# A change to a kernel

A Trainium2 kernel in raw Bass. Each change is traced through the code before it is run; then its result is given, and at the end why.

## The inputs

From the reference program:

~~~python
kernel_name = 'mk_seq_postln_d1_jaxref_r2_db3043'
_drawn_inputs = setup_inputs
def setup_inputs(seed: int=0):
    np.random.seed(seed)
    _w = jnp.asarray
    def _L0_attn_setup():
        import jax, jax.numpy as jnp
        import numpy as np
        import math
        D_MODEL = 512
        NHEAD = 16
        M = 128
        D_K = D_MODEL // NHEAD
        EPS = 1e-06
        def create_orf(key, d_k, m):
            k1, k2 = jax.random.split(key)
            n_blocks = math.ceil(m / d_k)
            blocks = jax.random.normal(k1, (n_blocks, d_k, d_k), dtype=jnp.float32)
            q, _ = jnp.linalg.qr(blocks)
            scale = jnp.linalg.norm(jax.random.normal(k2, (m, d_k), dtype=jnp.float32), axis=1)
            return scale[:, None] * q.reshape(-1, d_k)[:m]
        def feature_map(x, orf):
            m, d_k = orf.shape
            proj = x @ orf.T / d_k ** 0.25
            norm = jnp.sum(x * x, axis=-1, keepdims=True) / (2.0 * math.sqrt(d_k))
            return (jnp.exp(proj - norm) + EPS) / math.sqrt(m)
        key = jax.random.key(seed)
        ks = jax.random.split(key, 10)
        s = 1.0 / math.sqrt(D_MODEL)
        inp = {'x': jax.random.normal(ks[0], (4, 2048, D_MODEL), dtype=jnp.float32)}
        names = ['q', 'k', 'v', 'o']
        for i, n in enumerate(names):
            inp[f'W{n}'] = jax.random.uniform(ks[1 + 2 * i], (D_MODEL, D_MODEL), dtype=jnp.float32, minval=-s, maxval=s)
            inp[f'b{n}'] = jax.random.uniform(ks[2 + 2 * i], (D_MODEL,), dtype=jnp.float32, minval=-s, maxval=s)
        inp['orf'] = create_orf(ks[9], D_K, M)
        return inp
    _L0_attn_in = _L0_attn_setup()
    def _L0_ffn_setup():
        import jax, jax.numpy as jnp
        import numpy as np
        EPS = 1e-05
        @jax.custom_vjp
        def ste_quantize(w):
            scale = jnp.maximum(jnp.mean(jnp.abs(w)), EPS)
            return jnp.clip(jnp.round(w / scale), -1.0, 1.0)
        def _ste_fwd(w):
            return (ste_quantize(w), None)
        def _ste_bwd(_, g):
            return (g,)
        ste_quantize.defvjp(_ste_fwd, _ste_bwd)
        key = jax.random.key(seed)
        k1, k2 = jax.random.split(key)
        x = jax.random.normal(k1, (8, 4096, 512), dtype=jnp.float32)
        weight = jax.random.normal(k2, (512, 512), dtype=jnp.float32) * 0.02
        return {'x': x, 'weight': weight}
    _L0_ffn_in = _L0_ffn_setup()
    _d = {'L0_attn_x': _L0_attn_in['x'], 'L0_attn_Wq': _L0_attn_in['Wq'], 'L0_attn_bq': _L0_attn_in['bq'], 'L0_attn_Wk': _L0_attn_in['Wk'], 'L0_attn_bk': _L0_attn_in['bk'], 'L0_attn_Wv': _L0_attn_in['Wv'], 'L0_attn_bv': _L0_attn_in['bv'], 'L0_attn_Wo': _L0_attn_in['Wo'], 'L0_attn_bo': _L0_attn_in['bo'], 'L0_attn_orf': _L0_attn_in['orf'], 'L0_ffn_weight': _L0_ffn_in['weight']}
    _x0 = _d['L0_attn_x']
    _d['L0_attn_x'] = jax.random.normal(jax.random.fold_in(jax.random.key(seed), 1), (8, 1024, 512), dtype=_x0.dtype)
    del _x0
    return _d
def setup_inputs(seed=0):
    import zlib
    import numpy as np
    out = dict(_drawn_inputs(seed))
    spreads = {}
    factors = {}
    for name, (base, spread) in spreads.items():
        noise = np.random.default_rng([zlib.crc32(name.encode()), seed]).standard_normal(out[name].shape)
        drawn = base * np.exp(spread * noise) if base else spread * noise
        out[name] = jnp.asarray(drawn.astype(out[name].dtype))
    for name, factor in factors.items():
        out[name] = (out[name] * factor).astype(out[name].dtype)
    return out
~~~

## The kernel

This version passes the check below. Parts that the changes do not touch are left out, as marked.

~~~python
import math
from contextlib import ExitStack
import concourse.bass as bass
from concourse import mybir
F32, F32R = mybir.dt.float32, mybir.dt.float32r
ACT, ALU = mybir.ActivationFunctionType, mybir.AluOpType
B, L, D, H, DH, M = 8, 1024, 512, 16, 32, 128
P = 128
KT = D // P
TT = L // P
HG = 4
NG = H // HG
NU = 2 * NG
HALF = L // 2
EPS, LN_EPS, W_EPS = 1e-6, 1e-5, 1e-5
C_EXP = DH ** -0.25
A_SQ = math.sqrt(1.0 / (2.0 * math.sqrt(DH)) / C_EXP)
QK = 3 * DH + 2
WARM = 24
KK = 2 * DH + 4
def sums_on_pe(b, g):
    return b + 1 == B and g + 1 == NG
def is_key(u):
    return u % 2 == 0
def unit_stages(b, u):
    g = u // 2
    def later(k):
        n = NU * b + u + k
        return (n // NU, n % NU) if n < NU * B else None
    def project(unit, h, part):
        return [("P", *unit, h, part)] if unit else []
    def take(kind, unit, h):
        return [(kind, *unit, h)] if unit else []
    def f(*tiles):
        return [("F", b, u, n) for n in tiles]
    def xt(*tiles):
        return [("XT", b + 1, t) for t in tiles] if b + 1 < B else []
# ... lines 38 to 92 left out
def last_output_stages(b):
    def o(t, *chunks):
        return [("OK", b, t, k) for k in chunks or range(KT)]
    g = NG - 1
    seq = o(3) + [("R", b, g, 1, 0), ("AG", b, g, 1, 0), ("YT", b, 0), ("LN", b, 3), ("Y", b, 1)]
    seq += [("A", b, 5)] + o(4, 0, 1, 2) + [("YT", b, 1), ("FF", b, 0), ("R", b, g, 1, 1), ("AG", b, g, 1, 1), ("Y", b, 2)]
    seq += [("A", b, 6), ("A", b, 7)]
    for t in range(4, TT):
        seq += o(t, 3) + [("LN", b, t)] + (o(t + 1, 0, 1, 2) if t + 1 < TT else []) + [("YT", b, t - 2), ("ST", b, t - 4), ("Y", b, t - 1), ("FF", b, t - 3)]
    seq += [("YT", b, TT - 2), ("ST", b, TT - 4), ("Y", b, TT - 1), ("FF", b, TT - 3), ("YT", b, TT - 1), ("FF", b, TT - 2)]
    return seq + [("ST", b, TT - 3), ("FF", b, TT - 1), ("ST", b, TT - 2), ("ST", b, TT - 1)]
# ... lines 104 to 107 left out
    def v(t):
        return [("V", b + 1, t)]
# ... lines 110 to 120 left out
def projected(u, h):
    return [("P", 0, u, h, 0), ("P", 0, u, h, 1), ("S", 0, u, h), ("L", 0, u, h), ("Q", 0, u, h)]
def first(kind, *tiles):
    return [(kind, 0, t) for t in tiles]
PROLOGUE = [("W", 0, 0, 0), ("W", 0, 0, 1)] + first("XT", 0) + [("W", 0, 0, 2), ("W", 0, 0, 3)] + first("LW", 1)
# ... lines 126 to 131 left out
SCHEDULE = list(PROLOGUE)
# ... lines 133 to 136 left out
RING = {"V": (0, 1), "P": (0, 1), "O": (0, 1), "FF": (0, 1), "F": (2, 3, 4), "YT": (2, 3, 4)}
def ring(stage):
    if stage[0] == "OK":
        return (0, 1) if stage[2] < 2 else (0, 1, 2, 3, 4)
    if stage[0] in ("YT", "FF") and stage[1] + 1 == B:
        return (0, 1, 2, 3, 4)
    return RING.get(stage[0])
def bank_uses(seq):
    at = {stage: n for n, stage in enumerate(seq)}
    last = [(-1, None)] * 5
# ... lines 147 to 165 left out
def attention_kernel(nc, x, xt, wq, wk, wv, wo, wff, bias, bo, orf, out):
# ... lines 167 to 170 left out
    with ctx:
        def sb(name, shape, dt=F32):
            return ctx.enter_context(nc.sbuf_tensor(name, shape, dt))
        def sem(name):
            return ctx.enter_context(nc.semaphore(name))
        XH, XL = sb("x_hi", [P, KT, L], F32R), sb("x_lo", [P, KT, L], F32R)
        VA = sb("values_then_attention", [P, TT, D])
        ST = sb("stacks", [P, 2, 4 * L], F32R)
        WH = {w: sb(f"W{w}_hi", [P, KT, D], F32R) for w in "qkvo"}
        WL = {w: sb(f"W{w}_lo", [P, KT, D], F32R) for w in "qkvo"}
        WT3 = sb("W_ternary", [P, KT, D], F32R)
        EH, EL = sb("unit_hi", [P, 2, L], F32R), sb("unit_lo", [P, 2, L], F32R)
        SQ = sb("squares", [P, L])
        FE = sb("features", [P, 8, HG, M + 1])
        XR, X4 = sb("rows", [P, 4, D]), sb("fifth_x", [P, D])
        BO = sb("out_bias", [P, D])
        ident = sb("ident", [P, P])
        WQS = sb("orf_query", [P, HG, M], F32R)
        MA = sb("orf_key_a", [P, 2 * M], F32R)
        MB = sb("orf_key_b", [P, 2, 2 * M], F32R)
        ones = sb("ones", [P, P])
        KVS = sb("kv_ksum", [P, 2, 2 * P])
        KVT = sb("kv_ksum_t", [P, 2 * P])
        TQ, NT = sb("squares_turned", [P, HALF]), sb("norms_turned", [P, DH])
        NN = sb("norm_rows", [P, 2, 2, DH], F32R)
        DR = sb("den", [P, 2, HALF])
        DT = sb("dens_turned", [P, 16 * (DH + 2)])
        cols = sb("cols", [P, 128])
        def col(a, n=1):
            return cols[:, a:a + n]
        BC, ABC, BVC = col(0, NU), col(NU, NU), col(2 * NU, KT)
        EPSL, EXPO, EV = col(21), col(22), col(23)
        NSUM = col(96, DH)
        SC, HS, NHS = col(25), col(26), col(27)
        RSUM, CC, WSUM = col(28, 2 * NG), col(36, 2 * NG), col(44, KT)
# ... lines 206 to 208 left out
        def ln(kind, t, a, n=1):
            return stats[:, kind, t % 4, a:a + n]
        PS = [ctx.enter_context(nc.psum_tensor(f"ps{i}", [P, 512], F32)) for i in range(8)]
        ND, DN = PS[5:7], PS[7]
        class Signal:
            def __init__(self, name, per, credit=0, step=1):
                self.sem, self.per, self.credit, self.step = sem(name), per, credit, step
            def nth(self, batch, k):
                return (self.credit + k + batch * self.per) * self.step
# ... lines 218 to 221 left out
        a_xhi, a_v, a_p = Signal("x_hi_ready", TT), Signal("v_ready", TT), Signal("unit_hi_sq_ready", 4 * NU)
        a_exp, a_kc = Signal("features_ready", 8 * NU), Signal("kv_copied", 3 * NG)
        a_c = Signal("eps_sums_ready", 2 * NG)
        a_ahi = Signal("a_hi_ready", TT)
        a_y, a_yhi, a_out = Signal("y_ready", TT), Signal("y_hi_ready", TT), Signal("out_ready", TT)
        v_xlo, v_plo, v_n = Signal("x_lo_ready", 4, 4), Signal("unit_lo_ready", 2 * NU), Signal("norms_ready", 3 * NU, 2)
        v_sq, v_ns = Signal("squares_read", 2 * NU, 2), Signal("squares_summed", 2 * NU, 2)
# ... lines 229 to 232 left out
        v_alo, v_ylo = Signal("a_lo_ready", TT, TT), Signal("y_lo_ready", TT, 2)
# ... lines 234 to 242 left out
        def x_split(b, t):
            if b == 0:
                return v_xlo.sem, t + 1
            return (v_xlo.sem, v_xlo.nth(b, t + 1)) if t < 4 else (g_xlo.sem, g_xlo.nth(b - 1, t - 3))
        KEY_LIFTS, QUERY_LIFTS = 10, 12
        lifted = [Signal("keys_lifted", NG * KEY_LIFTS, 1, 16), Signal("queries_lifted", NG * QUERY_LIFTS, 1, 16)]
        KEY_NORMS, QUERY_NORMS = 4, 2
        n_lifted = [Signal("norms_lifted_even", NG * KEY_NORMS, 0, 16), Signal("norms_lifted_odd", NG * QUERY_NORMS, 0, 16)]
        def unit_lifted(eng, b, u):
            sig, count = lifted[u % 2], (KEY_LIFTS if is_key(u) else QUERY_LIFTS) * (u // 2 + 1)
            eng.wait_ge(sig.sem, sig.nth(b, count))
        def norms_lifted(eng, b, u):
            sig = n_lifted[u % 2]
            if b or u >= 0:
                eng.wait_ge(sig.sem, sig.nth(b, (KEY_NORMS if is_key(u) else QUERY_NORMS) * (u // 2 + 1)))
        s_ld, s_k, s_act, s_pool = (sem(n) for n in ("setup_loaded", "setup_consts", "setup_w_hi", "setup_ones"))
        s_wlo, s_chain, s_cols, s_orf = (sem(n) for n in ("setup_w_lo", "setup_chain", "setup_columns", "setup_orf"))
# ... lines 260 to 269 left out
        rounded = WT3[:, 0, 0:M]
        masks = KVS[:, 0:2, :].rearrange("p a (b m) -> p (a b) m", m=M)
        def x_stage(b, t):
            flat = (X4[:, :] if t == 4 else XR[:, t % 5, :]) if b else VA[:, t, :]
            return flat.rearrange("p (k c) -> p k c", k=KT)
        def normed(b, t):
            return XR[:, t % 4, :] if b + 1 < B else VA[:, t, :]
        last_hi, last_lo = (X[:, :, :].rearrange("p k (s d) -> p (k s) d", d=D) for X in (XH, XL))
        def group_tokens(g, at):
            t0, n = (4 * at[0], 4) if len(at) == 1 else (4 * at[0] + 2 * at[1], 2)
            return slice(t0, t0 + n), slice(P * g, P * (g + 1))
        def turned_rows(b, t):
            if b + 1 < B:
                return ST[:, 1, 2048:2560], ST[:, 1, 2560:3072]
            return last_hi[:, t, :], last_lo[:, t, :]
        def x_rows(t):
            return XR[:, t, :].rearrange("p (a m) -> p a m", a=HG) if t < 4 else FE[:, t - 4, :, 0:M]
# ... lines 287 to 299 left out
        BANKING = bank_uses(SCHEDULE)
        def steps():
            for stage, (bank, old) in zip(SCHEDULE, BANKING):
                ps = None if bank is None else PS[bank]
                yield stage[0], stage[1], stage[2:], ps, old
        block = ctx.enter_context(nc.Block())
        @block.sync
        def _(sp):
            def by_chunk(w):
                return w.rearrange("p (k o) -> p k o", k=KT)
            def load_x(b, t):
                sp.dma_start(x_stage(b, t), xt_tiles[b, t]).then_inc(d_xl[t].sem, 16)
# ... lines 312 to 323 left out
            def wait(semaphore, value):
                sp.wait_ge(semaphore, value)
                sp.sem_inc(s_pin, 1)
            def load_rows(b, t):
                sp.dma_start(x_rows(t), x_tiles[b, t].rearrange("p (a m) -> p a m", a=HG)).then_inc(d_xr[t].sem, 16)
            for kind, b, at, _, _ in steps():
# ... lines 330 to 350 left out
                elif kind == "LR":
# ... lines 352 to 354 left out
                    elif b + 1 < B:
                        wait(*x_split(b + 1, t + 5 if t < 3 else t))
                    else:
                        wait(d_st[t].sem, d_st[t].nth(b, 0))
                    load_rows(b, t)
                elif kind == "LIFT":
                    u = at[0]
                    slot = ST[:, u % 2, :].bitcast(F32)
                    hi, lo, sig = EH[:, u % 2, :].bitcast(F32), EL[:, u % 2, :].bitcast(F32), lifted[u % 2]
                    wait(t_f.sem, t_f.nth(b, 8 * (u - 1)))
                    wait(a_p.sem, a_p.nth(b, 4 * u + 3))
                    if u == 1:
                        wait(v_plo.sem, v_plo.nth(b, 2 * u + 2))
                        for h in (3, 0, 1, 2):
                            if h == 0:
                                wait(t_o.sem, t_o.nth(b, 0))
                            elif h == 2:
                                wait(t_ff.sem, t_ff.nth(b, 0))
                            c = slice(L * h, L * (h + 1))
                            for r, src in ((0, hi), (2 * DH, hi), (DH, lo)):
                                sp.dma_start(slot[r:r + DH, c], src[DH * h:DH * (h + 1), :]).then_inc(sig.sem, 16)
                        continue
                    for h in range(HG):
                        src = hi[DH * h:DH * (h + 1), :]
                        if is_key(u):
                            r, c = 2 * DH * (h % 2), L * (h // 2)
                            sp.dma_start(slot[r:r + DH, c:c + L], src).then_inc(sig.sem, 16)
                        else:
                            sp.dma_start(slot[0:DH, L * h:L * (h + 1)], src).then_inc(sig.sem, 16)
                            sp.dma_start(slot[2 * DH:3 * DH, L * h:L * (h + 1)], src).then_inc(sig.sem, 16)
                    if is_key(u):
                        for p in range(2):
                            sp.dma_start(slot[0:2 * DH, L * (2 + p):L * (3 + p)],
                                         hi[2 * DH * p:2 * DH * (p + 1), :]).then_inc(sig.sem, 16)
                    wait(v_plo.sem, v_plo.nth(b, 2 * u + 2))
                    for h in range(HG):
                        r, c = (2 * DH * (h % 2) + DH, L * (h // 2)) if is_key(u) else (DH, L * h)
                        sp.dma_start(slot[r:r + DH, c:c + L], lo[DH * h:DH * (h + 1), :]).then_inc(sig.sem, 16)
        @block.gpsimd
        def _(pool):
            filled = [1]
            def fill_where(t, base, pattern, cm, fill):
                pool.wait_ge(s_k, filled[0])
                filled[0] += 1
                nc.gpsimd.affine_select(out=t, in_=t, compare_op=ALU.not_equal, fill=fill, base=base,
                                        pattern=pattern, channel_multiplier=cm).then_inc(s_k, 1)
            nc.gpsimd.memset(ones[:, :], 1.0).then_inc(s_ones, 1)
            nc.gpsimd.memset(ident[:, :], 0.0)
            nc.gpsimd.memset(KVS[:, 0:2, :], 0.0)
            nc.gpsimd.memset(EXPO, -0.5)
            nc.gpsimd.memset(EPSL, EPS * L)
            for t in (WQS, MA, MB):
                last = nc.gpsimd.memset(t[:].bitcast(F32), 0.0)
            last.then_inc(s_k, 1)
            fill_where(ident[:, :], 0, [[-1, P]], 1, 1.0)
            k_rows = masks[2 * DH:KK].rearrange("p (a b) m -> p a b m", a=2)
            fill_where(k_rows, 0, [[0, 2], [-1, 2], [0, M]], 1, -1.0)
            fill_where(k_rows, -2, [[0, 2], [-1, 2], [0, M]], 1, -1.0)
            nc.gpsimd.memset(masks[3 * DH:QK], -1.0).then_inc(s_k, 1)
            pool.wait_ge(s_wlo, 12)
            nc.gpsimd.memset(FE[:, :, :, M:M + 1], 1.0).then_inc(s_pool, 1)
            def layer_scale(k, b, t):
                sig, n = g_ln[k], 3 * t
                pool.wait_ge(v_ln[k].sem, v_ln[k].nth(b, 3 * t + 3))
                nc.gpsimd.tensor_scalar(ln(k, t, 8), ln(k, t, 7), LN_EPS, None, ALU.add).then_inc(sig.sem, 1)
                pool.wait_ge(sig.sem, sig.nth(b, n + 1))
                nc.gpsimd.tensor_tensor(ln(k, t, 10), ln(k, t, 8), EXPO, ALU.pow).then_inc(sig.sem, 1)
                pool.wait_ge(sig.sem, sig.nth(b, n + 2))
                nc.gpsimd.tensor_scalar(ln(k, t, 11), ln(k, t, 6), ln(k, t, 10), -1.0, ALU.mult, ALU.mult).then_inc(sig.sem, 1)
            def wait(semaphore, value):
                pool.wait_ge(semaphore, value)
                pool.sem_inc(s_pin, 1)
            def lift_norms(b, u):
                slot = ST[:, u % 2, :].bitcast(F32)
                wait(t_f.sem, t_f.nth(b, 8 * (u - 1)))
                if u == 1:
                    wait(t_ff.sem, t_ff.nth(b, 0))
                wait(v_n.sem, v_n.nth(b, 3 * u + 3))
                for part in range(2):
                    if is_key(u):
                        for p in range(2):
                            row, c = 2 * DH + 2 * part, L * (2 + p)
                            pool.dma_start(slot[row:row + 2, c:c + L].rearrange("o (t c) -> o t c", c=DH),
                                           NN[2 * DH * p:2 * DH * (p + 1), u % 2, part, :].bitcast(F32))\
                                .then_inc(n_lifted[0].sem, 16)
                    else:
                        row = 3 * DH + part
                        pool.dma_start(slot[row:row + 1, :].rearrange("o (t c) -> o t c", c=DH),
                                       NN[:, u % 2, part, :].bitcast(F32)).then_inc(n_lifted[1].sem, 16)
            for kind, b, at, _, _ in steps():
                t = at[0] if at else 0
                if kind == "NL":
                    lift_norms(b, t)
                elif kind == "XT" and b and t >= 4:
                    c = slice(P * t, P * (t + 1))
                    pool.wait_ge(a_xhi.sem, a_xhi.nth(b, t + 1))
                    nc.gpsimd.tensor_tensor(XL[:, :, c], x_stage(b, t), XH[:, :, c].bitcast(F32),
                                            ALU.subtract).then_inc(g_xlo.sem, 1)
# ... lines 453 to 466 left out
        def _(act):
# ... lines 468 to 472 left out
            def split_hi(b, t):
                act.wait_ge(v_a.sem, v_a.nth(b, 6 + t // 4) + t % 4 // 2 + 1)
                if t < 2:
                    act.wait_ge(t_f.sem, t_f.nth(b, 8 * NU))
                else:
                    act.wait_ge(t_o.sem, t_o.nth(b, t - 1))
                nc.scalar.activation(ST[:, 1, D * (t % 2):D * (t % 2 + 1)], VA[:, t, :], ACT.Copy).then_inc(a_ahi.sem, 1)
            def apply_norm(k, b, t):
                act.wait_ge(g_ln[k].sem, g_ln[k].nth(b, 3 * t + 3))
                row = normed(b, t)
                nc.scalar.activation(row, row, ACT.Identity, scale=ln(k, t, 10), bias=ln(k, t, 11))\
                    .then_inc((a_y, a_out)[k].sem, 1)
            for kind, b, at, ps, _ in steps():
# ... lines 486 to 506 left out
                elif kind == "S":
# ... lines 508 to 511 left out
                    if h == 0:
                        unit_lifted(act, b, u - 2)
                    nc.scalar.activation(EH[:, u % 2, half], ps[:, :], ACT.Identity, bias=BC[:, u:u + 1]).then_inc(a_p.sem, 1)
                    act.wait_ge(v_sq.sem, v_sq.nth(b, 2 * (u - 1) + h + 1))
                    nc.scalar.activation(SQ[:, half], ps[:, :], ACT.Square, bias=ABC[:, u:u + 1],
                                         scale=A_SQ).then_inc(a_p.sem, 1)
                elif kind == "F":
# ... lines 519 to 531 left out
                    nc.scalar.activation(FE[:, n % 8, :, 0:M], ps[:, :].rearrange("p (a m) -> p a m", a=HG),
                                         ACT.Exp, scale=C_EXP).then_inc(a_exp.sem, 1)
                elif kind == "G" and at[1] == 7:
                    kv = ND[0]
                    act.wait_ge(t_g.sem, t_g.nth(b, 8 * u + 8))
                    nc.scalar.activation(EV, kv[:, M:M + 1], ACT.Copy, scale=EPS).then_inc(a_kc.sem, 1)
                    act.wait_ge(t_kvt.sem, t_kvt.nth(b, u))
                    act.wait_ge(a_kc.sem, a_kc.nth(b, 3 * u + 1))
# ... lines 540 to 573 left out
        def _(dve):
# ... lines 575 to 577 left out
            def link(ins):
                chain[0] += 1
                ins.then_inc(s_chain, 1)
                dve.wait_ge(s_chain, chain[0])
            def constant_columns():
                dve.wait_ge(s_k, 5)
                dve.wait_ge(s_ld, 16 * 3)
                nc.vector.tensor_scalar(ABC, BC, A_SQ, None, ALU.mult)
                for k in range(KT):
                    last = nc.vector.tensor_scalar(bv_rep[:, P * k:P * (k + 1)], ones[:, :], BVC[:, k:k + 1], None, ALU.mult)
                last.then_inc(s_cols, 1)
            def constant_rows():
# ... lines 590 to 593 left out
                for r in range(4):
                    a = r // 2
                    nc.vector.tensor_copy(MA[DH * r:DH * (r + 1), M * a:M * (a + 1)], wT[DH * r:DH * (r + 1), 0:M])
# ... lines 597 to 600 left out
                for p in range(2):
                    for a in range(2):
                        r = slice(DH * a, DH * (a + 1))
                        nc.vector.tensor_tensor(MB[r, p, M * a:M * (a + 1)], wT[r, 0:M], rounded[r, :].bitcast(F32), ALU.subtract)
                nc.vector.tensor_copy(WQS[3 * DH:QK, :, :], masks[3 * DH:QK])
                last = nc.vector.tensor_copy(MB[2 * DH:KK, :, :].rearrange("p a (b m) -> p (a b) m", b=2), masks[2 * DH:KK])
                last.then_inc(s_orf, 1)
            def weight_scale():
                dve.wait_ge(s_sum, 1)
                link(nc.vector.reduce_sum(SC, ND[1][:, 0:KT], axis=mybir.AxisListType.X))
                link(nc.vector.tensor_scalar(SC, SC, 1.0 / (D * D), W_EPS, ALU.mult, ALU.max))
                link(nc.vector.tensor_scalar(HS, SC, 0.5, None, ALU.mult))
                nc.vector.tensor_scalar(NHS, SC, -0.5, None, ALU.mult).then_inc(s_scale, 1)
            def ternary(k):
                dve.wait_ge(s_scale, 1)
                link(nc.vector.tensor_scalar(WT3[:, k, :], raw_ff[:, k, :], NHS, None, ALU.is_lt))
                nc.vector.scalar_tensor_tensor(out=WT3[:, k, :], in0=raw_ff[:, k, :], scalar=HS, in1=WT3[:, k, :].bitcast(F32),
                                               op0=ALU.is_gt, op1=ALU.subtract).then_inc(s_tern, 1)
            def layer_stats(k, b, t, source):
                sig, row, n = v_ln[k], normed(b, t), 3 * t
                source().then_inc(sig.sem, 1)
                dve.wait_ge(sig.sem, sig.nth(b, n + 1))
                nc.vector.bn_stats(ln(k, t, 0, 6), row).then_inc(sig.sem, 1)
                dve.wait_ge(sig.sem, sig.nth(b, n + 2))
                dve.sem_inc(s_pin, 1)
                nc.vector.bn_aggr(ln(k, t, 6, 2), ln(k, t, 0, 6)).then_inc(sig.sem, 1)
            def add_features(b, g, r):
                if r == 0:
                    return
                dve.wait_ge(a_exp.sem, a_exp.nth(b, 16 * g + r + 1))
                total = DR[:, 0, :].rearrange("p (a m) -> p a m", a=HG)
                if r == 1:
                    dve.wait_ge(v_a.sem, v_a.nth(b, max(2 * g - 1, 0)))
                    ins = nc.vector.tensor_tensor(total, FE[:, 0, :, 0:M], FE[:, 1, :, 0:M], ALU.add)
                else:
                    dve.wait_ge(v_ks.sem, v_ks.nth(b, 7 * g + r - 1))
                    ins = nc.vector.tensor_tensor(total, total, FE[:, r, :, 0:M], ALU.add)
                ins.then_inc(v_ks.sem, 1)
            def split_lo(b, t):
                dve.wait_ge(a_ahi.sem, a_ahi.nth(b, t + 1))
                nc.vector.tensor_tensor(ST[:, 1, 1024 + D * (t % 2):1024 + D * (t % 2 + 1)], VA[:, t, :],
                                        ST[:, 1, D * (t % 2):D * (t % 2 + 1)].bitcast(F32), ALU.subtract).then_inc(v_alo.sem, 1)
            for kind, b, at, ps, _ in steps():
# ... lines 644 to 673 left out
                elif kind == "Q":
                    h, half = at[1], slice(HALF * at[1], HALF * (at[1] + 1))
                    n = 2 * u + h
                    dve.wait_ge(a_p.sem, a_p.nth(b, 2 * n + 2))
                    dve.wait_ge(v_ns.sem, v_ns.nth(b, n))
                    nc.vector.transpose(TQ[:, :], SQ[:, half]).then_inc(v_sq.sem, 1)
                    dve.wait_ge(v_sq.sem, v_sq.nth(b, n + 1))
                    if h == 0:
                        dve.wait_ge(v_n.sem, v_n.nth(b, 3 * (u - 1) + 1))
                    nc.vector.reduce_sum(NSUM[:, 16 * h:16 * (h + 1)], TQ[:, :].rearrange("p (a c) -> p a c", c=DH),
                                         axis=mybir.AxisListType.X).then_inc(v_ns.sem, 1)
                elif kind == "N":
                    n = 3 * u
                    dve.wait_ge(v_ns.sem, v_ns.nth(b, 2 * u + 2))
                    dve.wait_ge(v_n.sem, v_n.nth(b, n))
                    nc.vector.transpose(NT[:, :], NSUM).then_inc(v_n.sem, 1)
                    dve.wait_ge(v_n.sem, v_n.nth(b, n + 1))
                    norms_lifted(dve, b, u - 2)
                    nc.vector.tensor_copy(NN[:, u % 2, 0, :], NT[:, :]).then_inc(v_n.sem, 1)
                    dve.wait_ge(v_n.sem, v_n.nth(b, n + 2))
                    nc.vector.tensor_tensor(NN[:, u % 2, 1, :], NT[:, :], NN[:, u % 2, 0, :].bitcast(F32), ALU.subtract).then_inc(v_n.sem, 1)
                elif kind == "KVT":
                    dve.wait_ge(t_kvt.sem, t_kvt.nth(b, u + 1))
                    nc.vector.tensor_copy(KVS[:, u % 2, :], DN[:, 0:2 * P]).then_inc(v_kvc.sem, 1)
                elif kind == "F" and is_key(u) and not sums_on_pe(b, u // 2):
                    add_features(b, u // 2, at[1])
# ... lines 700 to 754 left out
        def _(pe):
# ... lines 756 to 761 left out
            def products(out, terms):
                for n, (a, b) in enumerate(terms):
                    last = mm(out, a, b, start=(n == 0), stop=(n == len(terms) - 1))
                return last
            for kind, b, at, ps, old in steps():
# ... lines 767 to 802 left out
                elif kind == "F":
                    r = at[1]
                    if r == 0:
                        if b == 0 and u == 0:
                            pe.wait_ge(s_orf, 1)
                        unit_lifted(pe, b, u)
                        norms_lifted(pe, b, u)
                    slot = ST[:, u % 2, :]
                    if is_key(u):
                        for p in range(2):
                            at_a, at_b = L * p + P * r, L * (2 + p) + P * r
                            last = products(ps[:, 256 * p:256 * (p + 1)], [(slot[:, at_a:at_a + P], MA[:, :]),
                                                                          (slot[0:KK, at_b:at_b + P], MB[0:KK, p, :])])
                    else:
                        h, half = r % 4, r // 4
                        c = L * h + HALF * half
                        last = mm(ps[:, :], WQS[0:QK, h, :], slot[0:QK, c:c + HALF], start=True, stop=True)
                    last.then_inc(t_f.sem, 1)
                elif kind == "G":
                    r, kv = at[1], ND[0]
                    pe.wait_ge(a_exp.sem, a_exp.nth(b, 16 * u + r + 1))
                    if u == 0:
                        pe.wait_ge(a_v.sem, a_v.nth(b, r + 1))
# ... lines 826 to 865 left out
                elif kind == "O":
                    pe.wait_ge(v_alo.sem, v_alo.nth(b, u + 1))
                    if b == 0 and u == 0:
                        pe.wait_ge(s_wlo, 16)
                    ah = ST[:, 1, D * (u % 2):D * (u % 2 + 1)]
                    al = ST[:, 1, 1024 + D * (u % 2):1024 + D * (u % 2 + 1)]
                    terms = [t for k in range(KT) for t in (
                        (ah[:, P * k:P * (k + 1)], WH["o"][:, k, :]), (ah[:, P * k:P * (k + 1)], WL["o"][:, k, :]),
                        (al[:, P * k:P * (k + 1)], WH["o"][:, k, :]))]
                    products(ps[:, :], terms).then_inc(t_o.sem, 1)
                elif kind == "OK":
                    k = at[1]
# ... lines 878 to 897 left out
def kernel(**inputs):
# ... lines 899 to 902 left out
    def given(name):
        return _np.ascontiguousarray(inputs["L0_" + name])
    def weight(name):
        return _np.ascontiguousarray(given(name).T.reshape(KT, P, D).transpose(1, 0, 2)).reshape(P, KT * D)
    def columns(name):
        return given(name).reshape(KT, P).T
    x = given("attn_x")
    xt = x.reshape(B, TT, P, KT, P).transpose(0, 1, 4, 3, 2).reshape(B, TT, P, KT * P)
    bias = _np.zeros((P, NU + KT), _np.float32)
    bias[:, 0:NU:2], bias[:, 1:NU:2], bias[:, NU:] = columns("attn_bk"), columns("attn_bq"), columns("attn_bv")
    laid_out = {"x": x, "x_t": xt, "Wq_t": weight("attn_Wq"), "Wk_t": weight("attn_Wk"), "Wv_t": weight("attn_Wv"),
                "Wo_t": weight("attn_Wo"), "ffn_t": weight("ffn_weight"), "bias_columns": bias, "bo": given("attn_bo"),
                "orf_t": _np.tile(given("attn_orf").T, (4, 1))}
    nc = _bacc.Bacc("TRN2", target_bir_lowering=False, num_devices=1, dynamic_dma_scratch_size=4096)
    arrays, args = {}, []
    for name, a in laid_out.items():
        a = _np.ascontiguousarray(a)
        arrays["in_" + name] = a
        args.append(nc.dram_tensor("in_" + name, a.shape, _mybir.dt.from_np(a.dtype), kind="ExternalInput").ap())
    args.append(nc.dram_tensor("out_0", (B, L, D), _mybir.dt.float32, kind="ExternalOutput").ap())
# ... lines 923 to 926 left out
~~~

## The check

Each version is built for the chip and then run in the instruction-level simulator with its race detector on. The run must end, and the outputs must be finite and agree with the reference within bounds. A version can fail by a data race, a semaphore race, a deadlock, NaN or inf, wrong values, a read of memory that it has not written, or a refusal by the build. The simulator fills memory that was never written with NaN and refuses most reads of bytes that still belong to an earlier tile.

## Change 1, to the kernel above

~~~diff
--- before.py
+++ after.py
@@ -14,10 +14,10 @@
 HALF = L // 2
 EPS, LN_EPS, W_EPS = 1e-6, 1e-5, 1e-5
 C_EXP = DH ** -0.25
-A_SQ = math.sqrt(1.0 / (2.0 * math.sqrt(DH)) / C_EXP)
+A_KEY = math.sqrt(1.0 / (2.0 * math.sqrt(DH)))
+A_QUERY = math.sqrt(1.0 / (2.0 * math.sqrt(DH)) / C_EXP)
 QK = 3 * DH + 2
 WARM = 24
-KK = 2 * DH + 4
 def sums_on_pe(b, g):
     return b + 1 == B and g + 1 == NG
 def is_key(u):
@@ -175,7 +175,7 @@
             return ctx.enter_context(nc.semaphore(name))
         XH, XL = sb("x_hi", [P, KT, L], F32R), sb("x_lo", [P, KT, L], F32R)
         VA = sb("values_then_attention", [P, TT, D])
-        ST = sb("stacks", [P, 2, 4 * L], F32R)
+        KST, QST = sb("key_stack", [P, 3 * L], F32R), sb("query_stack", [P, 4 * L], F32R)
         WH = {w: sb(f"W{w}_hi", [P, KT, D], F32R) for w in "qkvo"}
         WL = {w: sb(f"W{w}_lo", [P, KT, D], F32R) for w in "qkvo"}
         WT3 = sb("W_ternary", [P, KT, D], F32R)
@@ -186,13 +186,13 @@
         BO = sb("out_bias", [P, D])
         ident = sb("ident", [P, P])
         WQS = sb("orf_query", [P, HG, M], F32R)
-        MA = sb("orf_key_a", [P, 2 * M], F32R)
-        MB = sb("orf_key_b", [P, 2, 2 * M], F32R)
+        MK = sb("orf_key", [P, 3, 2 * M], F32R)
         ones = sb("ones", [P, P])
         KVS = sb("kv_ksum", [P, 2, 2 * P])
         KVT = sb("kv_ksum_t", [P, 2 * P])
         TQ, NT = sb("squares_turned", [P, HALF]), sb("norms_turned", [P, DH])
-        NN = sb("norm_rows", [P, 2, 2, DH], F32R)
+        NN = sb("norm_rows", [P, 2, DH], F32R)
+        KN, NB = sb("key_norms", [P, 4, TT]), sb("key_bias", [P, HG * TT])
         DR = sb("den", [P, 2, HALF])
         DT = sb("dens_turned", [P, 16 * (DH + 2)])
         cols = sb("cols", [P, 128])
@@ -224,7 +224,7 @@
         a_c = Signal("eps_sums_ready", 2 * NG)
         a_ahi = Signal("a_hi_ready", TT)
         a_y, a_yhi, a_out = Signal("y_ready", TT), Signal("y_hi_ready", TT), Signal("out_ready", TT)
-        v_xlo, v_plo, v_n = Signal("x_lo_ready", 4, 4), Signal("unit_lo_ready", 2 * NU), Signal("norms_ready", 3 * NU, 2)
+        v_xlo, v_plo, v_n = Signal("x_lo_ready", 4, 4), Signal("unit_lo_ready", 2 * NU), Signal("norms_ready", 3 * NG, 2)
         v_sq, v_ns = Signal("squares_read", 2 * NU, 2), Signal("squares_summed", 2 * NU, 2)
         v_ks = Signal("features_added", 7 * NG)
         v_kvc = Signal("kv_ready", NG)
@@ -244,7 +244,7 @@
             if b == 0:
                 return v_xlo.sem, t + 1
             return (v_xlo.sem, v_xlo.nth(b, t + 1)) if t < 4 else (g_xlo.sem, g_xlo.nth(b - 1, t - 3))
-        KEY_LIFTS, QUERY_LIFTS = 10, 12
+        KEY_LIFTS, QUERY_LIFTS = 9, 12
         lifted = [Signal("keys_lifted", NG * KEY_LIFTS, 1, 16), Signal("queries_lifted", NG * QUERY_LIFTS, 1, 16)]
         KEY_NORMS, QUERY_NORMS = 4, 2
         n_lifted = [Signal("norms_lifted_even", NG * KEY_NORMS, 0, 16), Signal("norms_lifted_odd", NG * QUERY_NORMS, 0, 16)]
@@ -268,7 +268,7 @@
         orf_t = DR[:, 1, 0:P]
         bv_rep = DR[:, 0, :]
         rounded = WT3[:, 0, 0:M]
-        masks = KVS[:, 0:2, :].rearrange("p a (b m) -> p (a b) m", m=M)
+        minus_one = KVS[3 * DH:QK, :, :].rearrange("p a (b m) -> p (a b) m", m=M)
         def x_stage(b, t):
             flat = (X4[:, :] if t == 4 else XR[:, t % 5, :]) if b else VA[:, t, :]
             return flat.rearrange("p (k c) -> p k c", k=KT)
@@ -280,7 +280,7 @@
             return slice(t0, t0 + n), slice(P * g, P * (g + 1))
         def turned_rows(b, t):
             if b + 1 < B:
-                return ST[:, 1, 2048:2560], ST[:, 1, 2560:3072]
+                return QST[:, 2048:2560], QST[:, 2560:3072]
             return last_hi[:, t, :], last_lo[:, t, :]
         def x_rows(t):
             return XR[:, t, :].rearrange("p (a m) -> p a m", a=HG) if t < 4 else FE[:, t - 4, :, 0:M]
@@ -359,7 +359,7 @@
                     load_rows(b, t)
                 elif kind == "LIFT":
                     u = at[0]
-                    slot = ST[:, u % 2, :].bitcast(F32)
+                    slot = (KST if is_key(u) else QST)[:, :].bitcast(F32)
                     hi, lo, sig = EH[:, u % 2, :].bitcast(F32), EL[:, u % 2, :].bitcast(F32), lifted[u % 2]
                     wait(t_f.sem, t_f.nth(b, 8 * (u - 1)))
                     wait(a_p.sem, a_p.nth(b, 4 * u + 3))
@@ -374,22 +374,27 @@
                             for r, src in ((0, hi), (2 * DH, hi), (DH, lo)):
                                 sp.dma_start(slot[r:r + DH, c], src[DH * h:DH * (h + 1), :]).then_inc(sig.sem, 16)
                         continue
+                    if is_key(u):
+                        for n, r, h, k in ((0, 2 * DH, 0, 2), (1, DH, 1, 2), (2, 0, 2, 2), (0, 0, 0, 1), (2, 3 * DH, 3, 1)):
+                            sp.dma_start(slot[r:r + DH * k, L * n:L * (n + 1)], hi[DH * h:DH * (h + k), :]).then_inc(sig.sem, 16)
+                        wait(v_plo.sem, v_plo.nth(b, 2 * u + 2))
+                        for h, (n, r) in enumerate(((0, DH), (1, 0), (1, 3 * DH), (2, 2 * DH))):
+                            sp.dma_start(slot[r:r + DH, L * n:L * (n + 1)], lo[DH * h:DH * (h + 1), :]).then_inc(sig.sem, 16)
+                        continue
                     for h in range(HG):
                         src = hi[DH * h:DH * (h + 1), :]
-                        if is_key(u):
-                            r, c = 2 * DH * (h % 2), L * (h // 2)
-                            sp.dma_start(slot[r:r + DH, c:c + L], src).then_inc(sig.sem, 16)
-                        else:
-                            sp.dma_start(slot[0:DH, L * h:L * (h + 1)], src).then_inc(sig.sem, 16)
-                            sp.dma_start(slot[2 * DH:3 * DH, L * h:L * (h + 1)], src).then_inc(sig.sem, 16)
-                    if is_key(u):
-                        for p in range(2):
-                            sp.dma_start(slot[0:2 * DH, L * (2 + p):L * (3 + p)],
-                                         hi[2 * DH * p:2 * DH * (p + 1), :]).then_inc(sig.sem, 16)
+                        sp.dma_start(slot[0:DH, L * h:L * (h + 1)], src).then_inc(sig.sem, 16)
+                        sp.dma_start(slot[2 * DH:3 * DH, L * h:L * (h + 1)], src).then_inc(sig.sem, 16)
                     wait(v_plo.sem, v_plo.nth(b, 2 * u + 2))
                     for h in range(HG):
-                        r, c = (2 * DH * (h % 2) + DH, L * (h // 2)) if is_key(u) else (DH, L * h)
-                        sp.dma_start(slot[r:r + DH, c:c + L], lo[DH * h:DH * (h + 1), :]).then_inc(sig.sem, 16)
+                        sp.dma_start(slot[DH:2 * DH, L * h:L * (h + 1)], lo[DH * h:DH * (h + 1), :]).then_inc(sig.sem, 16)
+                elif kind == "NL" and is_key(at[0]):
+                    u = at[0]
+                    wait(v_ns.sem, v_ns.nth(b, 2 * u + 2))
+                    if b or u:
+                        wait(a_exp.sem, a_exp.nth(b, 8 * (u - 1)))
+                    for a in range(4):
+                        sp.dma_start(NB[DH * a:DH * (a + 1), :].rearrange("t (h r) -> h t r", h=HG), KN[:, a, :]).then_inc(n_lifted[0].sem, 16)
         @block.gpsimd
         def _(pool):
             filled = [1]
@@ -400,17 +405,13 @@
                                         pattern=pattern, channel_multiplier=cm).then_inc(s_k, 1)
             nc.gpsimd.memset(ones[:, :], 1.0).then_inc(s_ones, 1)
             nc.gpsimd.memset(ident[:, :], 0.0)
-            nc.gpsimd.memset(KVS[:, 0:2, :], 0.0)
             nc.gpsimd.memset(EXPO, -0.5)
             nc.gpsimd.memset(EPSL, EPS * L)
-            for t in (WQS, MA, MB):
+            for t in (WQS, MK):
                 last = nc.gpsimd.memset(t[:].bitcast(F32), 0.0)
             last.then_inc(s_k, 1)
             fill_where(ident[:, :], 0, [[-1, P]], 1, 1.0)
-            k_rows = masks[2 * DH:KK].rearrange("p (a b) m -> p a b m", a=2)
-            fill_where(k_rows, 0, [[0, 2], [-1, 2], [0, M]], 1, -1.0)
-            fill_where(k_rows, -2, [[0, 2], [-1, 2], [0, M]], 1, -1.0)
-            nc.gpsimd.memset(masks[3 * DH:QK], -1.0).then_inc(s_k, 1)
+            nc.gpsimd.memset(minus_one, -1.0).then_inc(s_k, 1)
             pool.wait_ge(s_wlo, 12)
             nc.gpsimd.memset(FE[:, :, :, M:M + 1], 1.0).then_inc(s_pool, 1)
             def layer_scale(k, b, t):
@@ -425,25 +426,18 @@
                 pool.wait_ge(semaphore, value)
                 pool.sem_inc(s_pin, 1)
             def lift_norms(b, u):
-                slot = ST[:, u % 2, :].bitcast(F32)
+                slot = QST[:, :].bitcast(F32)
                 wait(t_f.sem, t_f.nth(b, 8 * (u - 1)))
                 if u == 1:
                     wait(t_ff.sem, t_ff.nth(b, 0))
-                wait(v_n.sem, v_n.nth(b, 3 * u + 3))
+                wait(v_n.sem, v_n.nth(b, 3 * (u // 2) + 3))
                 for part in range(2):
-                    if is_key(u):
-                        for p in range(2):
-                            row, c = 2 * DH + 2 * part, L * (2 + p)
-                            pool.dma_start(slot[row:row + 2, c:c + L].rearrange("o (t c) -> o t c", c=DH),
-                                           NN[2 * DH * p:2 * DH * (p + 1), u % 2, part, :].bitcast(F32))\
-                                .then_inc(n_lifted[0].sem, 16)
-                    else:
-                        row = 3 * DH + part
-                        pool.dma_start(slot[row:row + 1, :].rearrange("o (t c) -> o t c", c=DH),
-                                       NN[:, u % 2, part, :].bitcast(F32)).then_inc(n_lifted[1].sem, 16)
+                    row = 3 * DH + part
+                    pool.dma_start(slot[row:row + 1, :].rearrange("o (t c) -> o t c", c=DH),
+                                   NN[:, part, :].bitcast(F32)).then_inc(n_lifted[1].sem, 16)
             for kind, b, at, _, _ in steps():
                 t = at[0] if at else 0
-                if kind == "NL":
+                if kind == "NL" and not is_key(t):
                     lift_norms(b, t)
                 elif kind == "XT" and b and t >= 4:
                     c = slice(P * t, P * (t + 1))
@@ -476,7 +470,7 @@
                     act.wait_ge(t_f.sem, t_f.nth(b, 8 * NU))
                 else:
                     act.wait_ge(t_o.sem, t_o.nth(b, t - 1))
-                nc.scalar.activation(ST[:, 1, D * (t % 2):D * (t % 2 + 1)], VA[:, t, :], ACT.Copy).then_inc(a_ahi.sem, 1)
+                nc.scalar.activation(QST[:, D * (t % 2):D * (t % 2 + 1)], VA[:, t, :], ACT.Copy).then_inc(a_ahi.sem, 1)
             def apply_norm(k, b, t):
                 act.wait_ge(g_ln[k].sem, g_ln[k].nth(b, 3 * t + 3))
                 row = normed(b, t)
@@ -514,7 +508,7 @@
                     nc.scalar.activation(EH[:, u % 2, half], ps[:, :], ACT.Identity, bias=BC[:, u:u + 1]).then_inc(a_p.sem, 1)
                     act.wait_ge(v_sq.sem, v_sq.nth(b, 2 * (u - 1) + h + 1))
                     nc.scalar.activation(SQ[:, half], ps[:, :], ACT.Square, bias=ABC[:, u:u + 1],
-                                         scale=A_SQ).then_inc(a_p.sem, 1)
+                                         scale=A_KEY if is_key(u) else A_QUERY).then_inc(a_p.sem, 1)
                 elif kind == "F":
                     n = 8 * u + at[1]
                     act.wait_ge(t_f.sem, t_f.nth(b, n + 1))
@@ -529,8 +523,16 @@
                             act.wait_ge(v_ks.sem, v_ks.nth(b, 7 * (v // 2) + max(r, 1)))
                     else:
                         act.wait_ge(t_gg.sem, t_gg.nth(b, v - 1 + r // 4 + 1))
-                    nc.scalar.activation(FE[:, n % 8, :, 0:M], ps[:, :].rearrange("p (a m) -> p a m", a=HG),
-                                         ACT.Exp, scale=C_EXP).then_inc(a_exp.sem, 1)
+                    if is_key(u):
+                        if r == 0:
+                            norms_lifted(act, b, u)
+                        for h in range(HG):
+                            last = nc.scalar.activation(FE[:, n % 8, h, 0:M], ps[:, M * h:M * (h + 1)], ACT.Exp,
+                                                        bias=NB[:, TT * h + r:TT * h + r + 1], scale=C_EXP)
+                        last.then_inc(a_exp.sem, 1)
+                    else:
+                        nc.scalar.activation(FE[:, n % 8, :, 0:M], ps[:, :].rearrange("p (a m) -> p a m", a=HG),
+                                             ACT.Exp, scale=C_EXP).then_inc(a_exp.sem, 1)
                 elif kind == "G" and at[1] == 7:
                     kv = ND[0]
                     act.wait_ge(t_g.sem, t_g.nth(b, 8 * u + 8))
@@ -580,9 +582,10 @@
                 ins.then_inc(s_chain, 1)
                 dve.wait_ge(s_chain, chain[0])
             def constant_columns():
-                dve.wait_ge(s_k, 5)
+                dve.wait_ge(s_k, 3)
                 dve.wait_ge(s_ld, 16 * 3)
-                nc.vector.tensor_scalar(ABC, BC, A_SQ, None, ALU.mult)
+                for k, scale in enumerate((A_KEY, A_QUERY)):
+                    nc.vector.tensor_scalar(ABC[:, k:NU:2], BC[:, k:NU:2], scale, None, ALU.mult)
                 for k in range(KT):
                     last = nc.vector.tensor_scalar(bv_rep[:, P * k:P * (k + 1)], ones[:, :], BVC[:, k:k + 1], None, ALU.mult)
                 last.then_inc(s_cols, 1)
@@ -591,20 +594,16 @@
                 for r in range(2):
                     for h in range(HG):
                         nc.vector.tensor_copy(WQS[DH * r:DH * (r + 1), h, :], wT[DH * r:DH * (r + 1), 0:M])
-                for r in range(4):
-                    a = r // 2
-                    nc.vector.tensor_copy(MA[DH * r:DH * (r + 1), M * a:M * (a + 1)], wT[DH * r:DH * (r + 1), 0:M])
+                for n, r, a in ((0, 0, 0), (0, 1, 0), (0, 3, 1), (1, 0, 0), (1, 2, 1), (1, 3, 1), (2, 1, 1), (2, 2, 1)):
+                    nc.vector.tensor_copy(MK[DH * r:DH * (r + 1), n, M * a:M * (a + 1)], wT[DH * r:DH * (r + 1), 0:M])
                 link(nc.vector.tensor_copy(rounded, wT[:, 0:M]))
                 for h in range(HG):
                     r = slice(2 * DH, 3 * DH)
                     nc.vector.tensor_tensor(WQS[r, h, :], wT[r, 0:M], rounded[r, :].bitcast(F32), ALU.subtract)
-                for p in range(2):
-                    for a in range(2):
-                        r = slice(DH * a, DH * (a + 1))
-                        nc.vector.tensor_tensor(MB[r, p, M * a:M * (a + 1)], wT[r, 0:M], rounded[r, :].bitcast(F32), ALU.subtract)
-                nc.vector.tensor_copy(WQS[3 * DH:QK, :, :], masks[3 * DH:QK])
-                last = nc.vector.tensor_copy(MB[2 * DH:KK, :, :].rearrange("p a (b m) -> p (a b) m", b=2), masks[2 * DH:KK])
-                last.then_inc(s_orf, 1)
+                for n, q, a in ((0, 2, 0), (1, 1, 0), (2, 0, 0), (2, 3, 1)):
+                    r = slice(DH * q, DH * (q + 1))
+                    nc.vector.tensor_tensor(MK[r, n, M * a:M * (a + 1)], wT[r, 0:M], rounded[r, :].bitcast(F32), ALU.subtract)
+                nc.vector.tensor_copy(WQS[3 * DH:QK, :, :], minus_one).then_inc(s_orf, 1)
             def weight_scale():
                 dve.wait_ge(s_sum, 1)
                 link(nc.vector.reduce_sum(SC, ND[1][:, 0:KT], axis=mybir.AxisListType.X))
@@ -638,8 +637,8 @@
                 ins.then_inc(v_ks.sem, 1)
             def split_lo(b, t):
                 dve.wait_ge(a_ahi.sem, a_ahi.nth(b, t + 1))
-                nc.vector.tensor_tensor(ST[:, 1, 1024 + D * (t % 2):1024 + D * (t % 2 + 1)], VA[:, t, :],
-                                        ST[:, 1, D * (t % 2):D * (t % 2 + 1)].bitcast(F32), ALU.subtract).then_inc(v_alo.sem, 1)
+                nc.vector.tensor_tensor(QST[:, 1024 + D * (t % 2):1024 + D * (t % 2 + 1)], VA[:, t, :],
+                                        QST[:, D * (t % 2):D * (t % 2 + 1)].bitcast(F32), ALU.subtract).then_inc(v_alo.sem, 1)
             for kind, b, at, ps, _ in steps():
                 u = at[0] if at else 0
                 if kind == "W":
@@ -678,20 +677,27 @@
                     dve.wait_ge(v_ns.sem, v_ns.nth(b, n))
                     nc.vector.transpose(TQ[:, :], SQ[:, half]).then_inc(v_sq.sem, 1)
                     dve.wait_ge(v_sq.sem, v_sq.nth(b, n + 1))
-                    if h == 0:
-                        dve.wait_ge(v_n.sem, v_n.nth(b, 3 * (u - 1) + 1))
-                    nc.vector.reduce_sum(NSUM[:, 16 * h:16 * (h + 1)], TQ[:, :].rearrange("p (a c) -> p a c", c=DH),
-                                         axis=mybir.AxisListType.X).then_inc(v_ns.sem, 1)
-                elif kind == "N":
-                    n = 3 * u
+                    blocks = TQ[:, :].rearrange("p (a c) -> p a c", c=DH)
+                    if is_key(u):
+                        if h == 0:
+                            norms_lifted(dve, b, u - 2)
+                        by_tile = KN[:, :, 4 * h:4 * (h + 1)].rearrange("p a t -> p t a")
+                        nc.vector.reduce_sum(by_tile, blocks.rearrange("p (t a) c -> p t a c", a=4),
+                                             axis=mybir.AxisListType.X, negate=True).then_inc(v_ns.sem, 1)
+                    else:
+                        if h == 0:
+                            dve.wait_ge(v_n.sem, v_n.nth(b, 3 * (u // 2 - 1) + 1))
+                        nc.vector.reduce_sum(NSUM[:, 16 * h:16 * (h + 1)], blocks, axis=mybir.AxisListType.X).then_inc(v_ns.sem, 1)
+                elif kind == "N" and not is_key(u):
+                    n = 3 * (u // 2)
                     dve.wait_ge(v_ns.sem, v_ns.nth(b, 2 * u + 2))
                     dve.wait_ge(v_n.sem, v_n.nth(b, n))
                     nc.vector.transpose(NT[:, :], NSUM).then_inc(v_n.sem, 1)
                     dve.wait_ge(v_n.sem, v_n.nth(b, n + 1))
                     norms_lifted(dve, b, u - 2)
-                    nc.vector.tensor_copy(NN[:, u % 2, 0, :], NT[:, :]).then_inc(v_n.sem, 1)
+                    nc.vector.tensor_copy(NN[:, 0, :], NT[:, :]).then_inc(v_n.sem, 1)
                     dve.wait_ge(v_n.sem, v_n.nth(b, n + 2))
-                    nc.vector.tensor_tensor(NN[:, u % 2, 1, :], NT[:, :], NN[:, u % 2, 0, :].bitcast(F32), ALU.subtract).then_inc(v_n.sem, 1)
+                    nc.vector.tensor_tensor(NN[:, 1, :], NT[:, :], NN[:, 0, :].bitcast(F32), ALU.subtract).then_inc(v_n.sem, 1)
                 elif kind == "KVT":
                     dve.wait_ge(t_kvt.sem, t_kvt.nth(b, u + 1))
                     nc.vector.tensor_copy(KVS[:, u % 2, :], DN[:, 0:2 * P]).then_inc(v_kvc.sem, 1)
@@ -806,17 +812,16 @@
                         if b == 0 and u == 0:
                             pe.wait_ge(s_orf, 1)
                         unit_lifted(pe, b, u)
-                        norms_lifted(pe, b, u)
-                    slot = ST[:, u % 2, :]
+                        if not is_key(u):
+                            norms_lifted(pe, b, u)
                     if is_key(u):
-                        for p in range(2):
-                            at_a, at_b = L * p + P * r, L * (2 + p) + P * r
-                            last = products(ps[:, 256 * p:256 * (p + 1)], [(slot[:, at_a:at_a + P], MA[:, :]),
-                                                                          (slot[0:KK, at_b:at_b + P], MB[0:KK, p, :])])
+                        for n in range(3):
+                            last = mm(ps[:, M * n:M * (n + 2)], KST[:, L * n + P * r:L * n + P * (r + 1)], MK[:, n, :],
+                                      start=(n == 0), stop=(n == 2), skip_group_check=True)
                     else:
                         h, half = r % 4, r // 4
                         c = L * h + HALF * half
-                        last = mm(ps[:, :], WQS[0:QK, h, :], slot[0:QK, c:c + HALF], start=True, stop=True)
+                        last = mm(ps[:, :], WQS[0:QK, h, :], QST[0:QK, c:c + HALF], start=True, stop=True)
                     last.then_inc(t_f.sem, 1)
                 elif kind == "G":
                     r, kv = at[1], ND[0]
@@ -867,8 +872,8 @@
                     pe.wait_ge(v_alo.sem, v_alo.nth(b, u + 1))
                     if b == 0 and u == 0:
                         pe.wait_ge(s_wlo, 16)
-                    ah = ST[:, 1, D * (u % 2):D * (u % 2 + 1)]
-                    al = ST[:, 1, 1024 + D * (u % 2):1024 + D * (u % 2 + 1)]
+                    ah = QST[:, D * (u % 2):D * (u % 2 + 1)]
+                    al = QST[:, 1024 + D * (u % 2):1024 + D * (u % 2 + 1)]
                     terms = [t for k in range(KT) for t in (
                         (ah[:, P * k:P * (k + 1)], WH["o"][:, k, :]), (ah[:, P * k:P * (k + 1)], WL["o"][:, k, :]),
                         (al[:, P * k:P * (k + 1)], WH["o"][:, k, :]))]
~~~

### Trace

1. The hunks, in order:
- Constants: A_SQ splits into A_KEY and A_QUERY; KK goes.
- Buffers: ST becomes KST (3L) and QST (4L); MA and MB become MK; NN halves; KN and NB are new.
- Counts: v_n per batch 3*NU to 3*NG; KEY_LIFTS 10 to 9; masks becomes minus_one.
- SP: key LIFT is rewritten; a key NL stage sends KN to NB by four DMAs.
- Pool: the KVS zero fill and two fills go; norm lifts serve queries only.
- ACT: Square scale by unit kind; key Exp in four calls with bias NB.
- DVE: s_k wait 5 to 3; MK fill; key Q writes KN; N serves queries only.
- PE: key F is three overlapping matmuls; ah and al move to QST.

2. Is the key stack complete? The five hi copies and four lo copies give these rows, in blocks of 32:
- chunk 0: hi0, lo0, hi0, hi1
- chunk 1: lo1, hi1, hi2, lo2
- chunk 2: hi2, hi3, lo3, hi3

All 12 blocks are written, by 5+4=9 DMAs, equal to KEY_LIFTS. MK chunk 0 has w in blocks 0,1 for the first column half, w in block 3 for the second, and low w in block 2 for the first. Head 0 gets hi.w, lo.w, hi.wlo and head 1 gets hi.w. Chunk 1 gives head 1 lo.w and hi.wlo, and head 2 hi.w and lo.w. Chunk 2 gives head 2 hi.wlo and head 3 all three. Each product occurs once; unused MK halves are zero from the memset.

3. Do the overlapping PSUM groups lose a sum? The outputs are columns 0:256, 128:384, 256:512 of one 2 KiB bank. Only n=0 has start. The Trainium skill (PSUM) says that clears the written bits of the bank and later matmuls add where a bit is set and overwrite where clear. So n=1 adds on 128:256 and overwrites 256:384; n=2 adds on 256:384 and overwrites 384:512. Every head is right, and t_f rises only with n=2. The definition of `mm`, which must pass skip_group_check on, is left out.

4. Are the setup counts met? s_k receives one from the MK memset, one from the ident fill, one from `memset(minus_one, -1.0)`: 3, the new wait. minus_one is KVS rows 96:98, shape [2, 4, 128], all written by that memset before `tensor_copy(WQS[3 * DH:QK...])`. The removed zero fill served only the mask rows among the printed reads, and the KVT copy writes each KVS slot whole. constant_rows is partly left out; its printed writes end with the s_orf increment PE waits on.

5. Is the norm arithmetic right? Exp computes exp(C_EXP*proj + bias), and the bias is not scaled, so it must be minus the sum of x²/(2√DH). A_KEY squared is exactly that. ABC columns 0,2,4,6 take A_KEY, and `bias[:, 0:NU:2]` is bk, so parity agrees. Queries keep the old value.

6. Is KN laid out as NB expects? The 32x32 transpose puts token 32*blk+c of head h at partition 32h+c; blk=4t+a. The reduce writes KN[32h+c, a, 4*half+t] negated, shape [P,4,4] from [P,4,4,32]. The DMA for a puts KN[32h+c, a, r] at NB[32a+c, 8h+r]. ACT reads NB column TT*h+r at partition 32a+c, which is token 128r+32a+c, the partition of that feature row. The four a values cover 128 partitions and 32 columns, so there is no unwritten byte.

7. Is that DMA address form sound? `NB[DH * a:DH * (a + 1), :].rearrange("t (h r) -> h t r", h=HG)` has h leading, with step 8 elements, and t, the partition, second. The Trainium skill (DMA) warns that an SBUF-side pattern whose non-leading dim steps partitions builds and runs but mis-addresses on the chip, and that the plain transposed form is rejected by the compiler. Here the leading dim is not a partition step at all. Taken by flat indexing, the pattern lands as step 6 found; taken by the dim-0 rule it leaves bytes of NB unwritten or is refused. No printed line settles which reading the build and simulator take. This stays an open risk, with no printed assertion against it. Shape [4,32,8] against [128,8] has equal 1024 elements, the same kind of pairing as the query norm lift.

8. Are KN and NB ordered? First trip b=0,u=0: SP waits v_ns at 2+2=4, both halves, then sends four DMAs, n_lifted[0]=64; ACT waits nth(0,4)=64 at r=0. Middle u=2: DVE waits norms_lifted(0)=64 before rewriting KN; SP waits a_exp through unit 0 (8*(2-1)=8) before rewriting NB. Boundary b=1,u=0: DVE waits 16*16=256, all of batch 0; SP waits 64-8=56, plus any credit of zero, which covers key unit 6. Last b=7,u=6: a_exp at 448+40=488 covers unit 4. The next rewrite never precedes its readers, and a later batch's DMAs cannot fill an earlier wait, because KN is rewritten only after the full previous count.

9. Does v_n still balance? Query u=1: Q waits 2-3+1=0; N waits 2, then 3, 4, and its third increment gives 5. lift_norms waits 2+0+3=5. Batch 1 u=1 N waits 2+12=14, and batch 0 gave 4*3=12 above the credit. The lines that give the credit of 2 are left out but unchanged. The NSUM rewrite follows the transpose of the previous query.

10. Can SP stall in a cycle? SP now stops at key NL until the Exp of unit u-2; LIFT(u) already stops for t_f of the same unit, one engine earlier. DVE's new wait in Q(u) needs NL(u-2), whose own wait is for Exp of u-4. Both point backwards in unit order. Exact placement in unit_stages is left out, so no cycle can be shown.

11. Stack reuse: LIFT(u) waits t_f 8*(u-1), the PE reads of unit u-2, which covers KST. QST keeps the t_o and t_ff waits at u=1, and turned_rows, split_hi, split_lo and O all name QST in the old offsets. SBUF use shrinks: 32 KiB to 28 KiB for the stacks, NN loses 256 bytes, KN and NB add 256.

12. Weighing: products, PSUM bits, counts and reuse close. The riskiest access is the NB scatter; its ordering closes by `wait(a_exp.sem, a_exp.nth(b, 8 * (u - 1)))` and `norms_lifted(act, b, u)`, while its address form stays the one doubt. If that form is not accepted, a build refusal is the likeliest failure. The forecast is a pass, with that reserve.

Verdict before the run: it passes the check (chance of passing: 66 in 100).

### Result

The version was refused by the build.

~~~text
AssertionError: Cannot rearrange SBTensorHandle or PSumTensorHandle across different partitions
  line 928, in kernel: attention_kernel(nc, *args)
  line 306, in attention_kernel: @block.sync
  line 397, in _: sp.dma_start(NB[DH * a:DH * (a + 1), :].rearrange("t (h r) -> h t r", h=HG), KN[:, a, :]).then_inc(n_lifted[0].sem, 16)
~~~

## Trying a fix

Step 7 left this fault open: it asked whether the build would take the form `"t (h r) -> h t r"` on `NB`. The message, at line 397 in the sync block, refuses that rearrange as one across different partitions. A repair needs each `NB` destination to keep its partitions leading, with `KEY_NORMS` matching the number of DMAs.

~~~diff
--- before.py
+++ after.py
@@ -247,5 +247,5 @@
         KEY_LIFTS, QUERY_LIFTS = 9, 12
         lifted = [Signal("keys_lifted", NG * KEY_LIFTS, 1, 16), Signal("queries_lifted", NG * QUERY_LIFTS, 1, 16)]
-        KEY_NORMS, QUERY_NORMS = 4, 2
+        KEY_NORMS, QUERY_NORMS = 4 * HG, 2
         n_lifted = [Signal("norms_lifted_even", NG * KEY_NORMS, 0, 16), Signal("norms_lifted_odd", NG * QUERY_NORMS, 0, 16)]
         def unit_lifted(eng, b, u):
@@ -395,5 +395,7 @@
                         wait(a_exp.sem, a_exp.nth(b, 8 * (u - 1)))
                     for a in range(4):
-                        sp.dma_start(NB[DH * a:DH * (a + 1), :].rearrange("t (h r) -> h t r", h=HG), KN[:, a, :]).then_inc(n_lifted[0].sem, 16)
+                        for h in range(HG):
+                            sp.dma_start(NB[DH * a:DH * (a + 1), TT * h:TT * (h + 1)],
+                                         KN[DH * h:DH * (h + 1), a, :]).then_inc(n_lifted[0].sem, 16)
         @block.gpsimd
         def _(pool):
~~~

Each DMA now pairs two plain [32, 8] slices with partitions leading, and the 16 of them write every byte of `NB`. `KEY_NORMS` of 16 raises both the per-batch total and the counts that ACT and DVE wait for, so the first wait becomes 256 and the last 8192. The build stopped in the first block, so a stale count or name in left-out lines, or a stall of SP at its new stage, may still show. A pass is more likely than not. Chance of passing: 77 in 100.

The patched version failed with a data race.

~~~text
RaceCondition: Serialization hazard (Pool instruction with Q7 core 6 writing SBUF partitions 96-111 then Pool instruction with Q7 core 0 writing SBUF partitions 96-111): the earlier instruction is Pool instruction #12 and engine Pool is only synchronized with Pool instructions through #10 when the current instruction issues; two Q7 cores both reading, or both writing, the same 16 SBUF partitions at the same time can corrupt data and hang the Pool engine (seen on trn2 hardware). Make the Pool engine wait for the earlier instruction's completion before it issues the current one.
Earlier instruction:
I-2180 :  PL TensorScalarAffineSelect out=[dt.float32@ident_set:[[128, 128], [1, 128]]] in=[R[Pool_val_1065353216_2181], dt.float32@ident_set:[[128, 128], [1, 128]]] base=0 pattern=[[-1, 128]] channel_multiplier=1 compare_op=AluOpType.not_equal fill_value=nan  update:S[setup_consts]++1
[cut]
~~~

### A second try, on top of the first

The first fault is gone: the version builds and runs, and a second fault that it hid now shows. Pool instruction #12 is the `ident` fill, which raises `setup_consts`, and Pool is synchronized only through #10 when the next writer of partitions 96-111 issues. The message is cut before naming that writer. It matches `memset(minus_one, -1.0)`: `minus_one` starts at partition 96, so Q7 core 0 serves it, while core 6 serves those partitions of `ident`. Before the change, two more `fill_where` calls stood between; the first waited for `s_k` at 2 and so for the `ident` fill. Change 1 removed both calls and their waits. The memset needs its own wait, for `filled[0]`, which is 2 there. Waiting inside the Pool block restores the lost order without restoring the dead fills.

~~~diff
--- before.py
+++ after.py
@@ -414,4 +414,5 @@
             last.then_inc(s_k, 1)
             fill_where(ident[:, :], 0, [[-1, P]], 1, 1.0)
+            pool.wait_ge(s_k, filled[0])
             nc.gpsimd.memset(minus_one, -1.0).then_inc(s_k, 1)
             pool.wait_ge(s_wlo, 12)
~~~

`s_k` reaches 2 from the MK memset and the `ident` fill alone, so the new wait always ends, and the memset still makes 3 for DVE. The later `FE` memset also covers partitions 96-111 from core 6; its wait on `s_wlo` likely follows DVE's wait for 3, as it followed the wait for 5 before. A stall of SP at the key norms, or a race in a left-out line, could still show, which keeps the forecast well below certainty. Chance of passing: 77 in 100.

The patched version passed the check.

The run confirms both repairs in the simulator; the patched version was not run on a chip. The wait cures the race: the first try's run lacked only that line. With the first try's hunks, which cure the refusal, it completes the repair. The wait gives up the overlap of the `ident` fill with `memset(minus_one, -1.0)`, and the norm scatter takes 16 DMAs a key unit instead of 4. No other printed place needs mending.

## Why change 1 failed

The rule that decides the refusal comes from the message: the builder asserts that a rearrange of an SBUF tensor may not move the partition axis. The Trainium skill's page on SBUF gives a matching rule for compute operands, and its DMA page gives one for DMA patterns: partitions come from dim 0 alone. Before the change, key norms reached the stack by Pool DMAs whose rearrange kept `o`, the partition axis, in front.

The race has its own rule. In a Pool compute instruction the Q7 cores are counted from the start partition of the operand, and program order does not hold one core back for another. Two writers of the same 16 partitions through different cores therefore need a completion wait between them. Before the change the waits inside the two removed mask fills supplied it, as a side effect.

On a chip. The build refuses this version, so no program exists and nothing reaches a chip.

The trace in hindsight. Step 7 quoted the right line and saw `h` lead with `t` second, then left it as "an open risk, with no printed assertion against it", and step 12 forecast a pass. It also called the shape "the same kind of pairing as the query norm lift". That holds for the equal element counts, not for the address form: the lift's `rearrange("o (t c) -> o t c", c=DH)` keeps its partition axis `o` in front and only splits columns. The printed rearranges of on-chip tensors keep the partition axis first; even the new `rearrange("p a t -> p t a")` permutes only behind `p`. The NB pattern was the one exception. That contrast, with the dim-0 rule that step 7 itself cited, weighed for a refusal rather than a pass.

Step 4 counted `s_k` rightly to 3 and asked what the removed zero fill had served, but not what the waits inside the two removed `fill_where` calls had ordered. A count that still adds up says nothing of the order between the instructions that raise it.

Of the other counts, 9 lifts, an `s_k` of 3, and 56 and 488 for `a_exp` hold in the patched version. The norm waits of 64 and 256 were right for 4 DMAs a key unit; with 16 they are 256 and 1024.

To carry over. When a change adds a rearrange on a raw SBUF or PSUM tensor (an `SBTensorHandle` or `PSumTensorHandle`, as the message puts it), read where the partition axis lands: this builder refuses it anywhere but in front, so a direct DMA between two such tensors that scatters partitions into columns, as here, must be written with both sides leading with partitions. One DMA can do it where the destination is a single row, as in the query norm lift; the scatter into `NB` was cut into several. The completion count must follow the number of DMAs. When a change removes a Pool instruction, look also for the wait that went with it: the Pool instructions on either side may reach the same partitions through different Q7 cores.
